# A change to a kernel

A Trainium2 kernel in raw Bass. Each change is traced through the code before it is run; then its result is given, and at the end why.

## The inputs

The reference program's inputs, by name, type and shape:

~~~text
L0_attn_x: float32 [4, 512, 128]
L0_attn_gamma: float32 [128]
L0_attn_beta: float32 [128]
L0_attn_Wg: float32 [128, 128]
L0_attn_bg: float32 [128]
L0_attn_Wc: float32 [128, 128]
L0_attn_bc: float32 [128]
L0_ffn_Wfc_s: float32 [128, 512]
L0_ffn_bfc_s: float32 [512]
L0_ffn_Wproj_s: float32 [512, 128]
L0_ffn_bproj_s: float32 [128]
L0_ffn_Wr: float32 [128, 8]
L0_ffn_Wfc: float32 [8, 128, 512]
L0_ffn_bfc: float32 [8, 512]
L0_ffn_Wproj: float32 [8, 512, 128]
L0_ffn_bproj: float32 [8, 128]
~~~

## The kernel

This version passes the check below. Parts that the changes do not touch are left out, as marked.

~~~python
from contextlib import ExitStack, contextmanager
import concourse.bass as bass
from concourse import mybir
F32 = mybir.dt.float32
F16 = mybir.dt.float16
I32 = mybir.dt.int32
BF16 = mybir.dt.bfloat16
ALU = mybir.AluOpType
ACT = mybir.ActivationFunctionType
AX = mybir.AxisListType
ds = bass.ds
P = 128
NB, T_SEQ, C = 4, 512, 128
N = NB * T_SEQ
NT = N // P
TG = T_SEQ // P
E = 8
HID = 512
J = HID // P
U = 4
G = -(-((2 * N + E * (P - 1)) // P) // U) * U
K = 2
KN = K * N
NC = K * NT
BODIES = G // U
AHEAD = 24
EPS = 1e-5
X_SCALE = 1024.0
TOP = 2.0 ** 14
TINY = 2.0 ** -40
BIG = 1e30
LAYERS = 2
assert G % U == 0 and C == P
def macaron(nc, x_in, gamma, beta, wg, bg, wc, bc, wfc_s, bfc_s, wproj_s, bproj_s, wr, wfc, bfc, wproj, bproj, out):
    x_rows = x_in.rearrange("b (t p) c -> p (b t) c", p=P)
    out_rows = out.rearrange("b (t p) c -> p (b t) c", p=P)
    xsplit_dram = [nc.dram_tensor(f"xsplit_{i}", (N, 2 * C), F16, kind="Internal").ap() for i in range(LAYERS)]
    routed_dram = [nc.dram_tensor(f"routed_{i}", (KN + G * P, C), F32, kind="Internal").ap() for i in range(LAYERS)]
    with ExitStack() as ctx:
        def sb(name, shape, dt=F32):
            return ctx.enter_context(nc.sbuf_tensor(name, shape, dt))
        def sem(name):
            return ctx.enter_context(nc.semaphore(name))
        ps = ctx.enter_context(nc.psum_tensor("ps", [P, 8 * 512], F32))
        def bank(b, n=512):
            return ps[:, b * 512:b * 512 + n]
        xs = sb("xs", [P, N])
        xn = sb("xn", [P, N])
        xatt = sb("xatt", [P, N])
        xsplit = sb("xsplit", [P, NT, 2, C], F16)
        xT = sb("xT", [P, 2, N], F16)
        xT32 = xT[:, :, :].bitcast(F32)
        wraw = sb("wraw", [P, 2 * (E + 1) * HID])
        w1raw = wraw[:, 0:(E + 1) * HID].rearrange("p (e h) -> p e h", e=E + 1)
        w2raw = wraw[:, (E + 1) * HID:].rearrange("p (e j c) -> p e j c", e=E + 1, j=J)
        w1 = sb("w1", [P, E + 1, 2, HID], F16)
        w2 = sb("w2", [P, E + 1, J, 2, C], F16)
        w1f = w1[:, :, :, :].rearrange("p e s h -> p (e s h)")
        w2f = w2[:, :, :, :, :].rearrange("p e j s c -> p (e j s c)")
        wr_raw = sb("wr_raw", [P, E])
        wr16 = sb("wr16", [P, 2, E], F16)
        b1rows = sb("b1rows", [(E + 1) * J, P])
        b1_rest = sb("b1_rest", [E * J, P])
        b1_parts = sb("b1_parts", [E * J, 3, P], BF16)
        b1_flat = sb("b1_flat", [3, E * HID], BF16)
        ones_bf = sb("ones_bf", [3, P], BF16)
        b1T = sb("b1T", [P, (E + 1) * J])
        b2rows = sb("b2rows", [E + 1, C])
        w_att_raw = sb("w_att_raw", [P, 2, C])
        w_att = sb("w_att", [P, 2, C])
        cols = sb("cols", [P, 4])
        half_bg = sb("half_bg", [P, 1])
        ident = sb("ident", [P, P])
        ident16 = sb("ident16", [P, P], F16)
        before = sb("before", [P, P], F16)
        ones16 = sb("ones16", [P, P], F16)
        ones_row = sb("ones_row", [4, P])
        rank8 = sb("rank8", [P, E])
        lane = sb("lane", [P, P], F16)
        slot_tile = sb("slot_tile", [P, G], F16)
        pair_no = sb("pair_no", [P, NC], F16)
        own_lane = sb("own_lane", [P, 1])
        carry = sb("carry", [P, E * NT])
# ... lines 84 to 99 left out
        scale_w = sb("scale_w", [P, 8])
        un = sb("un", [P, 8])
# ... lines 102 to 113 left out
        gatesT = sb("gatesT", [E + 1, N])
        used = sb("used", [P, E * NT], F16)
        upto = sb("upto", [P, E * NT])
        ahead = sb("ahead", [P, E * NT], F16)
        total = sb("total", [P, E], F16)
        tiles_i = sb("tiles_i", [P, 2, E], I32)
        tiles = sb("tiles", [P, E])
        tile_end = sb("tile_end", [P, E])
        tile_start = sb("tile_start", [P, E])
        ones8 = sb("ones8", [P, E])
        slot_of = sb("slot_of", [P, E * NT])
        slot_k = sb("slot_k", [P, K, NT * E])
        slot = sb("slot", [P, NC])
        slot_i = sb("slot_i", [P, 3, NC], I32)
        slot_g = sb("slot_g", [P, NC], F16)
        slot_p = sb("slot_p", [P, NC], F16)
        in_lane = sb("in_lane", [P, NC, P], F16)
        in_tile = sb("in_tile", [P, NC, G], F16)
        in_tile_id = sb("in_tile_id", [P, NC, 2, G], F16)
        held = sb("held", [P, 2, G])
        row_id = sb("row_id", [P, G])
        rt = sb("rt", [P, 5, G])
        ended = sb("ended", [P, G, E])
        gather_row = sb("gather_row", [P, G], I32)
        scatter_row = sb("scatter_row", [P, G], I32)
        tile_expert = sb("tile_expert", [P, G], I32)
        h_sh = sb("h_sh", [P, J, T_SEQ])
        hs_sh = sb("hs_sh", [P, 2, J, T_SEQ], F16)
        xg = sb("xg", [P, G * 2 * C], F16)
        routed = wraw[:, 0:K * N]
        xgT = sb("xgT", [P, 2, 2 * P], F16)
        h = h_sh[:, 0:2]
        hs = hs_sh[:, :, :, :].rearrange("p s j t -> p j s t")[:, 0:2]
        y_low = sb("y_low", [P, 2, C])
        y = sb("y", [P, U, C])
        att = wraw[:, K * N:K * N + 5 * 2 * T_SEQ].rearrange("p (k b t) -> p k b t", k=5, b=2)
        normT, zt, at_, bt, ht = (att[:, k] for k in range(5))
        zh = h_sh[:, 0:2]
        x_loaded = [sem(f"x_loaded_{g}") for g in range(NB)]
        small_loaded = sem("small_loaded")
        shared_loaded = sem("shared_loaded")
        routed_loaded = sem("routed_loaded")
        consts_made = sem("consts_made")
# ... lines 157 to 197 left out
        sh_up = sem("sh_up")
        sh_gelu = sem("sh_gelu")
        sh_high = sem("sh_high")
        sh_split = sem("sh_split")
        sh_down = sem("sh_down")
        gathered = [sem(f"gathered_{k}") for k in range(U)]
        scattered = [sem(f"scattered_{k}") for k in range(U)]
        xg_turned = sem("xg_turned")
        xgT_ready = sem("xgT_ready")
        b1_parts_ready = sem("b1_parts_ready")
        b1_flat_ready = sem("b1_flat_ready")
        h_slots_turned = sem("h_slots_turned")
        high_ready = sem("high_ready")
        y_low_ready = sem("y_low_ready")
        up_ready = sem("up_ready")
        gelu_ready = sem("gelu_ready")
        split_ready = sem("split_ready")
        down_ready = sem("down_ready")
        y_ready = sem("y_ready")
        routed_back = [sem(f"routed_back_{g}") for g in range(NB)]
# ... lines 218 to 229 left out
        SMALL = 10
        block = ctx.enter_context(nc.Block())
        class Steps:
            def __init__(self, eng, own_sem):
                self.eng, self.own_sem, self.count, self.moving = eng, own_sem, 0, 0
            def link(self, ins):
                ins.then_inc(self.own_sem, 1)
                self.count += 1
                self.eng.wait_ge(self.own_sem, self.moving + self.count)
            @contextmanager
            def loop(self, trips, links):
                start = self.count
                with self.eng.Fori(0, trips) as i:
                    self.moving = i * links
                    yield i
                self.moving = 0
                assert self.count == start + links, (self.count - start, links)
                self.count = start + trips * links
        @block.sync
        def _(sp):
            for g in range(NB):
                sp.dma_start(xs[:, g * T_SEQ:(g + 1) * T_SEQ].rearrange("p (t c) -> p t c", c=C),
                             x_rows[:, g * TG:(g + 1) * TG]).then_inc(x_loaded[g], 16)
            sp.dma_start(w1raw[:, E, :], wfc_s).then_inc(shared_loaded, 16)
            sp.dma_start(w2raw[:, E], wproj_s.rearrange("(j p) c -> p j c", p=P)).then_inc(shared_loaded, 16)
            for g in range(NB):
                sp.wait_ge(x_loaded[g], 16)
            sp.wait_ge(shared_loaded, 32)
            sp.dma_start(w1raw[:, 0:E], wfc.rearrange("e c h -> c e h")).then_inc(routed_loaded, 16)
            sp.dma_start(w2raw[:, 0:E], wproj.rearrange("e (j p) c -> p e j c", p=P)).then_inc(routed_loaded, 16)
            for layer in range(LAYERS):
                with sp.Fori(0, NB) as g:
                    sp.wait_ge(xsplit_ready, layer * NB + g + 1)
                    sp.dma_start(xsplit_dram[layer][ds(g * T_SEQ, T_SEQ), :].rearrange("(t p) c -> p t c", p=P),
                                 xsplit[:, ds(g * TG, TG)].rearrange("p t s c -> p t (s c)")).then_inc(xsplit_stored, 16)
                if layer == 0:
                    sp.wait_ge(b1_parts_ready, 1)
                    for s in range(3):
                        sp.dma_start(b1_flat[s:s + 1, :].rearrange("a (q c) -> a q c", c=P),
                                     b1_parts[:, s, :]).then_inc(b1_flat_ready, 16)
                for k in range(U):
                    sp.wait_ge(scattered[k], 16 * BODIES * (layer + 1))
                for g in range(NB):
                    for k in range(K):
                        sp.dma_start(routed[:, k * N + g * T_SEQ:k * N + (g + 1) * T_SEQ].rearrange(
                                         "p (t c) -> p t c", c=C),
                                     routed_dram[layer][k * N + g * T_SEQ:k * N + (g + 1) * T_SEQ, :].rearrange(
                                         "(t p) c -> p t c", p=P)).then_inc(routed_back[g], 16)
            with sp.Fori(0, NB) as g:
                sp.wait_ge(x_done, g + 1)
                sp.dma_start(out_rows[:, ds(g * TG, TG), :],
                             xs[:, ds(g * T_SEQ, T_SEQ)].rearrange("p (t c) -> p t c", c=C)).then_inc(out_stored, 16)
            sp.wait_ge(out_stored, 16 * NB)
            sp.wait_ge(xsplit_stored, 16 * NB * LAYERS)
        @block.gpsimd
        def _(pool):
            steps = Steps(pool, pool_step)
            pool.memset(ident[:, :], 0.0)
            pool.memset(before[:, :], 1.0)
            pool.memset(ones16[:, :], 1.0)
            pool.memset(ones_row[:, :], 1.0)
            pool.memset(ones8[:, :], 1.0)
            pool.memset(ones_bf[:, :], 1.0)
            pool.memset(carry[:, :], 1.0)
            pool.memset(minus_half[:, :, :], -0.5)
            pool.memset(peak[:, :], 0.0)
            pool.memset(gates[:, :, E:E + 1], 0.5)
            pool.iota(rank8[:, :], [[-1, E]], base=E, channel_multiplier=0, allow_small_or_imprecise_dtypes=True)
            pool.iota(lane[:, :], [[1, P]], base=0, channel_multiplier=0, allow_small_or_imprecise_dtypes=True)
            pool.iota(slot_tile[:, :], [[1, G]], base=0, channel_multiplier=0, allow_small_or_imprecise_dtypes=True)
            pool.iota(pair_no[:, :], [[1, NC]], base=1, channel_multiplier=0, allow_small_or_imprecise_dtypes=True)
            pool.iota(own_lane[:, :], [[0, 1]], base=0, channel_multiplier=1, allow_small_or_imprecise_dtypes=True)
            steps.link(pool.iota(spare_row[:, :], [[P, G]], base=KN + P, channel_multiplier=1,
# ... lines 303 to 309 left out
            def ln_rstd(layer, g):
                at = slice(g * TG, (g + 1) * TG)
                pool.wait_ge(var_ready, layer * NB + g + 1)
                steps.link(pool.tensor_scalar(veps[:, at], moments[:, at, 1], EPS, X_SCALE ** -2.0, ALU.add, ALU.mult))
                pool.tensor_tensor(rstd[:, at], veps[:, at], minus_half[:, 0], ALU.pow).then_inc(rstd_ready, 1)
            def att_rstd(g):
                at = slice(g * TG, (g + 1) * TG)
                pool.wait_ge(att_var_ready, g + 1)
                pool.tensor_tensor(att_r[:, :, at], att_q[:, :, at], minus_half[:, :, :], ALU.pow
                                   ).then_inc(att_rstd_ready, 1)
            for g in range(NB):
                ln_rstd(0, g)
            for layer in range(LAYERS):
# ... lines 323 to 326 left out
                def add_bias(g):
                    at = slice(g * T_SEQ, (g + 1) * T_SEQ)
                    pool.wait_ge(bias_moved, layer * NB + g + 1)
                    pool.tensor_tensor(xs[:, at], xs[:, at], xn[:, at], ALU.add).then_inc(bias_added, 1)
                add_bias(0)
                add_bias(1)
                pool.wait_ge(rows_ready, layer + 1)
                pool.wait_ge(xsplit_stored, 16 * NB * (layer + 1))
                def gather(i):
                    k, n = i % U, i // U
                    if layer * BODIES + n:
                        pool.wait_ge(gathered[k], 16 * (layer * BODIES + n))
                    pool.indirect_dma_start(
                        out=xg[:, i * 2 * C:(i + 1) * 2 * C], out_offset=None, in_=xsplit_dram[layer][:, :],
                        in_offset=bass.IndirectOffsetOnAxis(ap=gather_row[:, i:i + 1], axis=0),
                    ).then_inc(gathered[k], 16)
# ... lines 343 to 355 left out
                if layer == 0:
                    for s in range(NB + 2):
                        if 1 <= s <= NB:
                            at = slice((s - 1) * T_SEQ, s * T_SEQ)
                            pool.wait_ge(xatt_ready, s)
                            pool.tensor_tensor(xs[:, at], xs[:, at], xatt[:, at], ALU.add).then_inc(x_sum_ready, 1)
                        if s < NB:
                            att_rstd(s)
# ... lines 364 to 366 left out
        def _(act):
# ... lines 368 to 377 left out
            def ln_hi(layer, g):
                act.wait_ge(ln_ready, layer * NB + g + 1)
                act.copy(xsplit[:, g * TG:(g + 1) * TG, 0, :],
                         xn[:, g * T_SEQ:(g + 1) * T_SEQ].rearrange("p (t c) -> p t c", c=C)).then_inc(ln_high, 1)
            def move_xT(layer, g):
                act.wait_ge(xT_turned, layer * NB + g + 1)
                act.copy(xT32[:, :, g * (T_SEQ // 2):(g + 1) * (T_SEQ // 2)],
                         bank(4 + g % 2).rearrange("p (s t) -> p s t", s=2)).then_inc(xT_ready, 1)
# ... lines 386 to 390 left out
            for layer in range(LAYERS):
                def sh_act(g, j):
                    act.wait_ge(sh_up, layer * NB * J + g * J + j + 1)
                    act.activation(h_sh[:, j, :], bank(j), ACT.Gelu_apprx_tanh, scale=un[:, 0:1],
                                   bias=b1T[:, E * J + j:E * J + j + 1]).then_inc(sh_gelu, 1)
                def sh_hi(g, j):
                    if j < J - layer:
                        act.wait_ge(sh_gelu, layer * NB * J + g * J + j + 1)
                        act.activation(hs_sh[:, 0, j, :], h_sh[:, j, :], ACT.Identity,
                                       scale=scale_w[:, 2:3]).then_inc(sh_high, 1)
                def high_weights(which, q):
                    e = slice(q * E // NB, (q + 1) * E // NB)
                    act.wait_ge(scales_ready, 1)
                    if which == 0:
                        act.activation(w1[:, e, 0, :], w1raw[:, e], ACT.Identity,
                                       scale=scale_w[:, 4:5]).then_inc(weights_hi, 1)
                    else:
                        act.activation(w2[:, e, :, 0, :], w2raw[:, e], ACT.Identity,
                                       scale=scale_w[:, 5:6]).then_inc(weights_hi, 1)
                for j in range(3):
                    sh_act(0, j)
                    if j:
                        sh_hi(0, j - 1)
                act.wait_ge(gap_ready, layer + 1)
                act.activation(gap_tanh[:, :], gap[:, :], ACT.Tanh, scale=un[:, 5:6]).then_inc(gap_tanh_ready, 1)
                sh_act(0, 3)
                sh_hi(0, 2)
                sh_hi(0, 3)
                def move_gates(g):
                    act.wait_ge(gates_turned, layer * NB + g + 1)
                    act.copy(gatesT[:, g * T_SEQ:(g + 1) * T_SEQ], bank((7, 5, 5, 4)[g])[0:E + 1, :]
                             ).then_inc(gatesT_ready, 1)
                def move_bias(g):
                    act.wait_ge(bias_ready, layer * NB + g + 1)
                    act.copy(xn[:, g * T_SEQ:(g + 1) * T_SEQ], bank((4, 7, 7, 5)[g])).then_inc(bias_moved, 1)
# ... lines 426 to 430 left out
                for g in range(1, NB):
                    sh_act(g, 0)
                    for j in range(J):
                        if j + 1 < J:
                            sh_act(g, j + 1)
                        sh_hi(g, j)
                    if layer == 0 and g <= 2:
                        for q in range(NB):
                            high_weights(g - 1, q)
                def gelu(i, par):
                    act.wait_ge(up_ready, layer * G + i + 1)
                    act.activation(h[:, par, :], bank(par), ACT.Gelu_apprx_tanh,
                                   scale=un[:, 2:3]).then_inc(gelu_ready, 1)
                def high(i, par):
                    act.wait_ge(h_slots_turned, layer * G + i + 1)
                    act.activation(hs[:, par, 0, :], bank(2 + par), ACT.Identity,
                                   scale=scale_w[:, 6:7]).then_inc(high_ready, 1)
                def move_low(i, par):
                    act.wait_ge(down_ready, layer * G + i + 1)
                    act.copy(y_low[:, par, :], bank(4 + par)[:, C:2 * C]).then_inc(y_low_ready, 1)
                gelu(0, 0)
                gelu(1, 1)
                high(0, 0)
                with act.Fori(0, BODIES - 1) as n:
                    for k in range(U):
                        gelu(n * U + k + 2, k % 2)
# ... lines 457 to 464 left out
                if layer == 0:
                    for s in range(1, NB + 4):
# ... lines 467 to 476 left out
                        if s <= NB:
                            act.wait_ge(norm_turned, b + 1)
                            act.activation(normT[:, par], bank(0), ACT.Identity, scale=cols[:, 0:1],
                                           bias=cols[:, 1:2]).then_inc(normT_ready, 1)
                            act.wait_ge(gates_in, b + 1)
                            if b >= 2:
                                act.wait_ge(hT_ready, b - 1)
                            act.activation(zh[:, par], bank(1), ACT.Tanh, scale=0.5,
                                           bias=half_bg[:, 0:1]).then_inc(tanh_ready, 1)
                            act.wait_ge(tanh_ready, b + 1)
                            act.activation(zt[:, par], zh[:, par], ACT.Copy, scale=0.5, bias=0.5)
                            act.activation(at_[:, par], zh[:, par], ACT.Copy, scale=-0.5,
                                           bias=0.5).then_inc(z_ready, 1)
                        if 3 <= s < NB + 3:
                            ln_hi(1, s - 3)
        @block.vector
        def _(dve):
            steps = Steps(dve, dve_step)
            link = steps.link
            def add_stats(g):
                for t in range(g * TG, (g + 1) * TG):
                    ins = dve.bn_stats(bn[:, t, :], xs[:, t * C:(t + 1) * C])
                link(ins)
                for t in range(g * TG, (g + 1) * TG):
                    ins = dve.bn_aggr(moments[:, t, :], bn[:, t, :])
                return ins
            def normalize(dst, factor, g):
                for t in range(g * TG, (g + 1) * TG):
                    ins = dve.tensor_scalar(dst[:, t * C:(t + 1) * C], xs[:, t * C:(t + 1) * C], moments[:, t, 0:1],
                                            factor[:, t:t + 1], ALU.subtract, ALU.mult)
                return ins
            def ln_norm(layer, g):
                dve.wait_ge(rstd_ready, layer * NB + g + 1)
                normalize(xn, rstd, g).then_inc(ln_ready, 1)
            def ln_low(layer, g):
                dve.wait_ge(ln_high, layer * NB + g + 1)
                dve.tensor_tensor(xsplit[:, g * TG:(g + 1) * TG, 1, :],
                                  xn[:, g * T_SEQ:(g + 1) * T_SEQ].rearrange("p (t c) -> p t c", c=C),
                                  xsplit[:, g * TG:(g + 1) * TG, 0, :], ALU.subtract).then_inc(xsplit_ready, 1)
            def spread_peaks(n, first, rnd):
                dve.wait_ge(peaksT_ready, rnd)
                link(dve.tensor_reduce(peak_max[0:n, :], bank(7)[0:n, 0:P], AX.X, ALU.max))
                dve.tensor_scalar(peak_diag[0:n, 0:n], ident[0:n, 0:n], peak_max[0:n, 0:1], None,
                                  ALU.mult).then_inc(peak_diag_ready, 1)
                dve.wait_ge(peaks_spread, rnd)
                dve.tensor_copy(peak_all[:, first:first + n], bank(7, n))
                link(dve.tensor_copy(bound[:, first:first + n], bank(7, n)))
            def scales(c, n, u):
                at = slice(c, c + n)
                link(dve.scalar_tensor_tensor(bound[:, c + 2:c + 3], bound[:, c:c + 1], float(P), peak_all[:, 2:3],
                                              ALU.mult, ALU.add))
                link(dve.tensor_scalar(pow2[:, at].bitcast(I32), bound[:, at].bitcast(I32), 0x7F800000, None,
                                       ALU.bitwise_and))
                link(dve.tensor_scalar(pow2[:, at], pow2[:, at], TINY, None, ALU.max))
                dve.tensor_scalar(un[:, u:u + 1], pow2[:, c:c + 1], 1.0 / (TOP * X_SCALE), None, ALU.mult)
                dve.scalar_tensor_tensor(un[:, u + 1:u + 2], pow2[:, c + 2:c + 3], TOP ** -2.0, pow2[:, c + 1:c + 2],
                                         ALU.mult, ALU.mult)
                link(dve.reciprocal(inv[:, at], pow2[:, at]))
                link(dve.tensor_scalar(scale_w[:, at], inv[:, at], TOP, None, ALU.mult))
            def first_scales():
# ... lines 537 to 545 left out
                scales(0, 4, 0)
                dve.tensor_scalar(un[:, 4:5], un[:, 1:2], 0.5, None, ALU.mult)
                dve.tensor_scalar(un[:, 5:6], pow2[:, 3:4], 0.5 / (TOP * X_SCALE), None, ALU.mult)
                link(dve.tensor_scalar(wr16[:, 0, :], wr_raw[:, :], scale_w[:, 3:4], None, ALU.mult))
                dve.scalar_tensor_tensor(wr16[:, 1, :], wr_raw[:, :], scale_w[:, 3:4], wr16[:, 0, :], ALU.mult,
                                         ALU.subtract).then_inc(router_w_ready, 1)
                dve.tensor_scalar(half_bg[:, :], cols[:, 2:3], 0.5, None, ALU.mult)
                dve.wait_ge(att_w_turned, 1)
                dve.tensor_copy(b1T[:, :], bank(0, (E + 1) * J))
                link(dve.tensor_copy(w_att[:, :, :].rearrange("p k c -> p (k c)"), bank(1, 2 * C)))
            def split_shared():
                for raw, hi, lo, col in ((w1raw[:, E], w1[:, E, 0], w1[:, E, 1], 0),
                                         (w2raw[:, E], w2[:, E, :, 0], w2[:, E, :, 1], 1)):
                    link(dve.tensor_scalar(hi, raw, scale_w[:, col:col + 1], None, ALU.mult))
                    ins = dve.scalar_tensor_tensor(lo, raw, scale_w[:, col:col + 1], hi, ALU.mult, ALU.subtract)
                ins.then_inc(weights_split, 1)
            def routed_scales():
                spread_peaks(2, 4, 2)
                scales(4, 3, 2)
                dve.memset(pick[:, 2, 0:1], 0.0).then_inc(scales_ready, 1)
                link(dve.tensor_scalar(b1_rest[:, :], b1rows[0:E * J, :], scale_w[0:E * J, 4:5], X_SCALE, ALU.mult,
                                       ALU.mult))
                for s in range(3):
                    ins = dve.tensor_copy(b1_parts[:, s, :], b1_rest[:, :])
                    if s < 2:
                        link(ins)
                        link(dve.tensor_tensor(b1_rest[:, :], b1_rest[:, :], b1_parts[:, s, :], ALU.subtract))
                ins.then_inc(b1_parts_ready, 1)
            def choose(k, src):
                v = [pick[:, n, :].rearrange("p (t e) -> p t e", e=E) for n in range(2)]
                ranks = rank8[:, :].unsqueeze(1).broadcast_to([P, NT, E])
                link(dve.tensor_reduce(best[:, k, :], src, AX.X, ALU.max))
                link(dve.tensor_tensor(v[0], src, best[:, k, :].unsqueeze(2).broadcast_to([P, NT, E]), ALU.is_equal))
                link(dve.tensor_tensor(v[1], v[0], ranks, ALU.mult))
                link(dve.tensor_reduce(top_rank[:, :], v[1], AX.X, ALU.max))
                link(dve.tensor_tensor(chosen[:, k], ranks, top_rank[:, :].unsqueeze(2).broadcast_to([P, NT, E]),
                                       ALU.is_equal))
            def sh_lo(layer, g, j):
                if layer and j == J - 1:
                    dve.wait_ge(sh_gelu, layer * NB * J + g * J + j + 1)
                    link(dve.tensor_scalar(hs_sh[:, 0, j, :], h_sh[:, j, :], scale_w[:, 2:3], None, ALU.mult))
                else:
                    dve.wait_ge(sh_high, layer * NB * J + g * (J - layer) + j + 1)
                dve.scalar_tensor_tensor(hs_sh[:, 1, j, :], h_sh[:, j, :], scale_w[:, 2:3], hs_sh[:, 0, j, :],
                                         ALU.mult, ALU.subtract).then_inc(sh_split, 1)
            def sh_add(layer, g):
                at = slice(g * T_SEQ, (g + 1) * T_SEQ)
                dve.wait_ge(bias_added, layer * NB + g + 1)
                dve.wait_ge(sh_down, layer * NB + g + 1)
                dve.scalar_tensor_tensor(xs[:, at], bank(4 + g % 2), un[:, 4:5], xs[:, at], ALU.mult, ALU.add)
            def low_weights(which, q):
                e = slice(q * E // NB, (q + 1) * E // NB)
                dve.wait_ge(weights_hi, which * NB + q + 1)
                if which == 0:
                    return dve.scalar_tensor_tensor(w1[:, e, 1, :], w1raw[:, e], scale_w[:, 4:5], w1[:, e, 0, :],
                                                    ALU.mult, ALU.subtract)
                return dve.scalar_tensor_tensor(w2[:, e, :, 1, :], w2raw[:, e], scale_w[:, 5:6], w2[:, e, :, 0, :],
                                                ALU.mult, ALU.subtract)
# ... lines 604 to 617 left out
            def route(layer):
# ... lines 619 to 625 left out
                choose(1, logits2[:, :, :])
                dve.tensor_tensor(gap[:, :], best[:, 1, :], best[:, 0, :], ALU.subtract).then_inc(gap_ready, 1)
                link(dve.tensor_tensor(used[:, :].rearrange("p (e t) -> p t e", e=E), chosen[:, 0], chosen[:, 1],
                                       ALU.add))
                link(dve.tensor_tensor_scan(upto[:, :], carry[:, :], used[:, :], 0.0, ALU.mult, ALU.add))
                dve.tensor_copy(total[:, :].unsqueeze(2), upto[:, :].rearrange("p (e t) -> p e t", e=E)[:, :, NT - 1:NT])
                dve.tensor_tensor(ahead[:, :], upto[:, :], used[:, :], ALU.subtract).then_inc(used_ready, 1)
                make_gates(layer)
                sh_lo(layer, 0, 0)
# ... lines 635 to 674 left out
                link(dve.scalar_tensor_tensor(rt[:, 2, :], rt[:, 0, :], 0.0, spare_row[:, :], ALU.is_lt, ALU.mult))
                dve.tensor_tensor(scatter_row[:, :], rt[:, 0, :], rt[:, 2, :], ALU.add)
                link(dve.tensor_tensor(rt[:, 3, :], rt[:, 0, :], rt[:, 1, :], ALU.add))
                dve.tensor_scalar(gather_row[:, :], rt[:, 3, :], 0.0, None, ALU.max).then_inc(rows_ready, 1)
                link(dve.tensor_tensor(ended[:, :, :], slot_tile[:, :].unsqueeze(2).broadcast_to([P, G, E]),
                                       tile_end[:, :].unsqueeze(1).broadcast_to([P, G, E]), ALU.is_ge))
                link(dve.tensor_reduce(rt[:, 4, :], ended[:, :, :], AX.X, ALU.add))
                dve.tensor_scalar(tile_expert[:, :], rt[:, 4, :], float(E - 1), None, ALU.min
                                  ).then_inc(experts_ready, 1)
            def make_gates(layer):
                dve.wait_ge(gap_tanh_ready, layer + 1)
                dve.tensor_scalar(gate[:, 0, :], gap_tanh[:, :], -0.25, 0.25, ALU.mult, ALU.add)
                link(dve.tensor_scalar(gate[:, 1, :], gap_tanh[:, :], 0.25, 0.25, ALU.mult, ALU.add))
                for k in range(K):
                    ins = dve.tensor_tensor(gates_k[:, k], chosen[:, k],
                                            gate[:, k, :].unsqueeze(2).broadcast_to([P, NT, E]), ALU.mult)
                link(ins)
                dve.tensor_tensor(gates[:, :, 0:E], gates_k[:, 0], gates_k[:, 1], ALU.add).then_inc(gates_ready, 1)
            def routed_tiles(layer):
                def move_xg(i, par):
                    dve.wait_ge(xg_turned, layer * G + i + 1)
                    dve.tensor_copy(xgT[:, par, :], bank(6 + par, P).bitcast(F16)).then_inc(xgT_ready, 1)
                def low(i, par):
                    dve.wait_ge(high_ready, layer * G + i + 1)
                    dve.scalar_tensor_tensor(hs[:, par, 1, :], bank(2 + par), scale_w[:, 6:7], hs[:, par, 0, :],
                                             ALU.mult, ALU.subtract).then_inc(split_ready, 1)
                def sum_y(i, k, sent):
                    if sent is not None:
                        dve.wait_ge(scattered[k], 16 * sent)
                    dve.wait_ge(y_low_ready, layer * G + i + 1)
                    dve.tensor_tensor(y[:, k, :], bank(4 + k % 2, C), y_low[:, k % 2, :], ALU.add).then_inc(y_ready, 1)
                def body(n, sent):
                    for k in range(U):
                        i = n * U + k
                        if not isinstance(n, int) or i + 3 < G:
                            move_xg(i + 3, (k + 1) % 2)
                        if not isinstance(n, int) or i + 1 < G:
                            low(i + 1, (k + 1) % 2)
                        sum_y(i, k, sent)
                for i in range(3):
                    move_xg(i, i % 2)
                low(0, 0)
                body(0, layer * BODIES if layer else None)
                with dve.Fori(1, BODIES - 1) as n:
                    body(n, layer * BODIES + n)
                body(BODIES - 1, layer * BODIES + BODIES - 1)
            def combine(layer, g):
                dve.wait_ge(routed_back[g], 16 * K * (layer + 1))
                for k in range(K):
                    for t in range(g * TG, (g + 1) * TG):
                        at = slice(t * C, (t + 1) * C)
                        ins = dve.scalar_tensor_tensor(xs[:, at], routed[:, k * N + t * C:k * N + (t + 1) * C],
                                                       gate_un[:, k, t:t + 1], xs[:, at], ALU.mult, ALU.add)
                    if k == 0:
                        link(ins)
                return ins
            def att_stats(g):
                at = slice(g * TG, (g + 1) * TG)
                link(add_stats(g))
                dve.tensor_scalar(att_q[:, 0, at], moments[:, at, 1], EPS, None, ALU.add)
                link(dve.tensor_scalar(att_v[:, 0, at], moments[:, at, 1], EPS, None, ALU.add))
                link(dve.reciprocal(att_v[:, 1, at], att_v[:, 0, at]))
                link(dve.tensor_tensor(att_v[:, 2, at], moments[:, at, 1], att_v[:, 1, at], ALU.mult))
                dve.tensor_scalar(att_q[:, 1, at], att_v[:, 2, at], EPS, None, ALU.add).then_inc(att_var_ready, 1)
            def gru():
                for s in range(NB + 4):
                    if 1 <= s <= NB:
                        dve.wait_ge(att_rstd_ready, s)
                        normalize(xatt, att_r[:, 0], s - 1).then_inc(xatt_ready, 1)
                    if 2 <= s < NB + 2:
                        b, par = s - 2, s % 2
# ... lines 746 to 751 left out
                        dve.tensor_tensor_scan(ht[:, par], at_[:, par], bt[:, par], 0.0, ALU.mult,
                                               ALU.add).then_inc(hT_ready, 1)
                    if s < NB:
                        link(combine(0, s))
# ... lines 756 to 767 left out
            def routed_peaks():
                dve.wait_ge(routed_loaded, 32)
                dve.tensor_reduce(peak[:, 4:5], w1raw[:, 0:E].rearrange("p e h -> p (e h)"), AX.X, ALU.max,
                                  apply_absolute_value=True)
                dve.tensor_reduce(peak[:, 5:6], w2raw[:, 0:E].rearrange("p e j c -> p (e j c)"), AX.X, ALU.max,
                                  apply_absolute_value=True).then_inc(peaks_ready, 1)
# ... lines 774 to 797 left out
        def _(pe):
            def transpose_peaks(n, first, rnd):
                pe.wait_ge(peaks_ready, rnd)
                pe.transpose(bank(7)[0:n, 0:P], peak[:, first:first + n], ident[:, :]).then_inc(peaksT_ready, 1)
                pe.wait_ge(peak_diag_ready, rnd)
                pe.matmul(bank(7, n), ones_row[0:n, :], peak_diag[0:n, 0:n], start=True,
                          stop=True).then_inc(peaks_spread, 1)
            def three(out, wh, wl, xh, xl, first, last):
                pe.matmul(out, wh, xh, start=first, stop=False, skip_group_check=True)
                pe.matmul(out, wh, xl, start=False, stop=False, skip_group_check=True)
                return pe.matmul(out, wl, xh, start=False, stop=last, skip_group_check=True)
            regs = [pe.alloc_register(f"expert_{k}") for k in range(U + 3)]
            pe.wait_ge(consts_made, 1)
            def prepare_weights():
                transpose_peaks(4, 0, 1)
                pe.wait_ge(small_loaded, 16 * (SMALL + 1))
                pe.transpose(bank(0, (E + 1) * J), b1rows[:, :], ident[0:(E + 1) * J, 0:(E + 1) * J])
                pe.transpose(bank(1)[:, 0:C], w_att_raw[:, 0], ident[:, :])
                pe.transpose(bank(1)[:, C:2 * C], w_att_raw[:, 1], ident[:, :]).then_inc(att_w_turned, 1)
            def turn_x(layer, g):
                pe.wait_ge(xsplit_ready, layer * NB + g + 1)
                if g >= 2:
                    pe.wait_ge(xT_ready, layer * NB + g - 1)
                for s in range(2):
                    for t in range(TG):
                        ins = pe.transpose(bank(4 + g % 2).bitcast(F16)[:, s * T_SEQ + t * P:s * T_SEQ + (t + 1) * P],
                                           xsplit[:, g * TG + t, s, :], ident16[:, :])
                ins.then_inc(xT_turned, 1)
            def router(layer, g):
                pe.wait_ge(xT_ready, layer * NB + g + 1)
                for t in range(g * TG, (g + 1) * TG):
                    at = slice(t * 2 * E, (t + 1) * 2 * E)
                    pe.matmul(bank(7)[:, at], xT[:, 0, t * P:(t + 1) * P], wr16[:, :, :].rearrange("p s e -> p (s e)"),
                              start=True, stop=False)
                    ins = pe.matmul(bank(7)[:, at], xT[:, 1, t * P:(t + 1) * P],
                                    wr16[:, :, :].rearrange("p s e -> p (s e)"), start=False, stop=True)
                ins.then_inc(logits_ready, 1)
# ... lines 835 to 840 left out
            for layer in range(LAYERS):
                def sh_first(g, j):
                    three(bank(j), w1[:, E, 0, j * P:(j + 1) * P], w1[:, E, 1, j * P:(j + 1) * P],
                          xT[:, 0, g * T_SEQ:(g + 1) * T_SEQ], xT[:, 1, g * T_SEQ:(g + 1) * T_SEQ], True, True
                          ).then_inc(sh_up, 1)
                def sh_second(g, j):
                    pe.wait_ge(sh_split, layer * NB * J + g * J + j + 1)
                    for t in range(TG):
                        hh, hl = (hs_sh[:, s, j, t * P:(t + 1) * P] for s in range(2))
                        ins = three(bank(4 + g % 2)[:, t * C:(t + 1) * C], hh, hl, w2[:, E, j, 0], w2[:, E, j, 1],
                                    j == 0 and t == 0, j == J - 1)
                    if j == J - 1:
                        ins.then_inc(sh_down, 1)
                def turn_gates(g, b):
                    for t in range(TG):
                        ins = pe.transpose(bank(b)[0:E + 1, t * P:(t + 1) * P], gates[:, g * TG + t, :], ident[:, :])
                    ins.then_inc(gates_turned, 1)
                def gate_biases(g, b):
                    pe.wait_ge(gatesT_ready, layer * NB + g + 1)
                    for t in range(TG):
                        ins = pe.matmul(bank(b)[:, t * P:(t + 1) * P],
                                        gatesT[:, (g * TG + t) * P:(g * TG + t + 1) * P], b2rows[:, :], start=True,
                                        stop=True)
                    ins.then_inc(bias_ready, 1)
                def held_pairs():
                    pe.wait_ge(pair_ids_ready, layer + 1)
                    pe.wait_ge(lane_ids_ready, layer + 1)
                    for n in range(NC):
                        if n % (NC // 2) == 0:
                            pe.wait_ge(in_lane_ready, layer * 2 + n // (NC // 2) + 1)
                        ins = pe.matmul(bank(6, 2 * G), in_lane[:, n, :], in_tile_id[:, n].rearrange("p s g -> p (s g)"),
                                        start=(n == 0), stop=(n == NC - 1))
                    ins.then_inc(held_ready, 1)
# ... lines 874 to 877 left out
                pe.wait_ge(used_ready, layer + 1)
                pe.matmul(bank(6, P), before[:, :], used[:, :], start=True, stop=False)
                pe.matmul(bank(6, P), ones16[:, :], ahead[:, :], start=False, stop=True)
                pe.matmul(bank(6)[:, P:P + E], ones16[:, :], total[:, :], start=True, stop=True).then_inc(rank_ready, 1)
                pe.wait_ge(gates_ready, layer + 1)
# ... lines 883 to 889 left out
                pe.wait_ge(bias_moved, layer * NB + 2)
                gate_biases(2, 7)
                gate_biases(3, 5)
                for g in range(NB):
                    if g == 1:
                        pe.wait_ge(bias_moved, layer * NB + NB)
                    if layer == 0 and g == 1:
                        transpose_peaks(2, 4, 2)
                    for j in range(J):
                        if g == 0 and j == 3:
                            held_pairs()
                        sh_second(g, j)
                        if g + 1 < NB:
                            sh_first(g + 1, j)
                def turn(i, k, sent):
                    pe.wait_ge(gathered[k % U], 16 * (layer * BODIES + sent))
                    for s in range(2):
                        ins = pe.transpose(bank(6 + k % 2, P).bitcast(F16)[:, s * P:(s + 1) * P],
                                           xg[:, ds(i * 2 * C + s * C, C)], ident16[:, :])
                    ins.then_inc(xg_turned, 1)
                def up(i, par, e):
                    pe.wait_ge(xgT_ready, layer * G + i + 1)
                    wh, wl = (w1f[:, ds(e * (2 * HID) + s * HID, HID)] for s in range(2))
                    xh, xl = xgT[:, par, 0:P], xgT[:, par, P:2 * P]
                    pe.matmul(bank(par), xh, wh, start=True, stop=False)
                    pe.matmul(bank(par), xl, wh, start=False, stop=False)
                    pe.matmul(bank(par), xh, wl, start=False, stop=False)
                    pe.matmul(bank(par), ones_bf[:, :], b1_flat[:, ds(e * HID, HID)], start=False,
                              stop=True).then_inc(up_ready, 1)
                def turn_h(i, par):
                    pe.wait_ge(gelu_ready, layer * G + i + 1)
                    for j in range(J):
                        ins = pe.transpose(bank(2 + par)[:, j * P:(j + 1) * P], h[:, par, j * P:(j + 1) * P],
                                           ident[:, :])
                    ins.then_inc(h_slots_turned, 1)
                def down(i, par, e):
                    pe.wait_ge(split_ready, layer * G + i + 1)
                    for j in range(J):
                        hh, hl = (hs[:, par, s, j * P:(j + 1) * P] for s in range(2))
                        at = e * (2 * HID) + j * 2 * C
                        pe.matmul(bank(4 + par, 2 * C), hh, w2f[:, ds(at, 2 * C)], start=(j == 0), stop=False,
                                  skip_group_check=True)
                        ins = pe.matmul(bank(4 + par, C), hl, w2f[:, ds(at, C)], start=False, stop=(j == J - 1),
                                        skip_group_check=True)
                    ins.then_inc(down_ready, 1)
                def expert_regs(first, n, regs):
                    pe.load(regs[0:n], tile_expert[0:1, ds(first, n)])
                    return [pe.snap(r, min_val=0, max_val=E - 1) for r in regs[0:n]]
                pe.wait_ge(experts_ready, layer + 1)
                if layer == 0:
                    pe.wait_ge(b1_flat_ready, 16 * 3)
                    pe.wait_ge(weights_low, 1)
                e = expert_regs(0, 3, regs)
                turn(0, 0, 1)
                turn(1, 1, 1)
                up(0, 0, e[0])
                turn(2, 2, 1)
                up(1, 1, e[1])
                turn_h(0, 0)
                turn(3, 3, 1)
                up(2, 0, e[2])
                with pe.Fori(0, BODIES - 1) as n:
                    e = expert_regs(n * U, U + 3, regs)
                    for k in range(U):
                        turn_h(n * U + k + 1, (k + 1) % 2)
                        down(n * U + k, k % 2, e[k])
                        turn(n * U + k + 4, k, n + 2)
                        up(n * U + k + 3, (k + 1) % 2, e[k + 3])
                e = expert_regs(G - U, U, regs)
                for k in range(U):
                    i = G - U + k
# ... lines 961 to 993 left out
_INS = ["L0_attn_x", "L0_attn_gamma", "L0_attn_beta", "L0_attn_Wg", "L0_attn_bg", "L0_attn_Wc", "L0_attn_bc",
        "L0_ffn_Wfc_s", "L0_ffn_bfc_s", "L0_ffn_Wproj_s", "L0_ffn_bproj_s", "L0_ffn_Wr", "L0_ffn_Wfc", "L0_ffn_bfc",
        "L0_ffn_Wproj", "L0_ffn_bproj"]
def kernel(**inputs):
# ... lines 998 to 1002 left out
    for name in _INS:
        a = np.ascontiguousarray(inputs[name])
        arrays[f"in_{name}"] = a
        args.append(nc.dram_tensor(f"in_{name}", a.shape, mybir.dt.from_np(a.dtype), kind="ExternalInput").ap())
    out = nc.dram_tensor("out_x", (NB, T_SEQ, C), F32, kind="ExternalOutput").ap()
# ... lines 1008 to 1011 left out
~~~

## The check

Each version is built for the chip and then run in the instruction-level simulator with its race detector on. The run must end, and the outputs must be finite and agree with the reference within bounds. A version can fail by a data race, a semaphore race, a deadlock, NaN or inf, wrong values, a read of memory that it has not written, or a refusal by the build. The simulator fills memory that was never written with NaN and refuses most reads of bytes that still belong to an earlier tile.

## Change 1, to the kernel above

~~~diff
--- before.py
+++ after.py
@@ -4,7 +4,6 @@
 F32 = mybir.dt.float32
 F16 = mybir.dt.float16
 I32 = mybir.dt.int32
-BF16 = mybir.dt.bfloat16
 ALU = mybir.AluOpType
 ACT = mybir.ActivationFunctionType
 AX = mybir.AxisListType
@@ -46,7 +45,6 @@
             return ps[:, b * 512:b * 512 + n]
         xs = sb("xs", [P, N])
         xn = sb("xn", [P, N])
-        xatt = sb("xatt", [P, N])
         xsplit = sb("xsplit", [P, NT, 2, C], F16)
         xT = sb("xT", [P, 2, N], F16)
         xT32 = xT[:, :, :].bitcast(F32)
@@ -60,10 +58,7 @@
         wr_raw = sb("wr_raw", [P, E])
         wr16 = sb("wr16", [P, 2, E], F16)
         b1rows = sb("b1rows", [(E + 1) * J, P])
-        b1_rest = sb("b1_rest", [E * J, P])
-        b1_parts = sb("b1_parts", [E * J, 3, P], BF16)
-        b1_flat = sb("b1_flat", [3, E * HID], BF16)
-        ones_bf = sb("ones_bf", [3, P], BF16)
+        b1_all = sb("b1_all", [P, E * HID])
         b1T = sb("b1T", [P, (E + 1) * J])
         b2rows = sb("b2rows", [E + 1, C])
         w_att_raw = sb("w_att_raw", [P, 2, C])
@@ -127,7 +122,6 @@
         slot_i = sb("slot_i", [P, 3, NC], I32)
         slot_g = sb("slot_g", [P, NC], F16)
         slot_p = sb("slot_p", [P, NC], F16)
-        in_lane = sb("in_lane", [P, NC, P], F16)
         in_tile = sb("in_tile", [P, NC, G], F16)
         in_tile_id = sb("in_tile_id", [P, NC, 2, G], F16)
         held = sb("held", [P, 2, G])
@@ -140,10 +134,13 @@
         h_sh = sb("h_sh", [P, J, T_SEQ])
         hs_sh = sb("hs_sh", [P, 2, J, T_SEQ], F16)
         xg = sb("xg", [P, G * 2 * C], F16)
+        in_lane = xg[:, 0:NC * P].rearrange("p (n l) -> p n l", n=NC)
+        xatt = xg[:, 0:2 * N].bitcast(F32)
         routed = wraw[:, 0:K * N]
         xgT = sb("xgT", [P, 2, 2 * P], F16)
         h = h_sh[:, 0:2]
         hs = hs_sh[:, :, :, :].rearrange("p s j t -> p j s t")[:, 0:2]
+        up_sum = h_sh[:, 2:4]
         y_low = sb("y_low", [P, 2, C])
         y = sb("y", [P, U, C])
         att = wraw[:, K * N:K * N + 5 * 2 * T_SEQ].rearrange("p (k b t) -> p k b t", k=5, b=2)
@@ -204,8 +201,8 @@
         scattered = [sem(f"scattered_{k}") for k in range(U)]
         xg_turned = sem("xg_turned")
         xgT_ready = sem("xgT_ready")
-        b1_parts_ready = sem("b1_parts_ready")
-        b1_flat_ready = sem("b1_flat_ready")
+        b1_loaded = sem("b1_loaded")
+        sum_ready = sem("sum_ready")
         h_slots_turned = sem("h_slots_turned")
         high_ready = sem("high_ready")
         y_low_ready = sem("y_low_ready")
@@ -257,16 +254,13 @@
             sp.wait_ge(shared_loaded, 32)
             sp.dma_start(w1raw[:, 0:E], wfc.rearrange("e c h -> c e h")).then_inc(routed_loaded, 16)
             sp.dma_start(w2raw[:, 0:E], wproj.rearrange("e (j p) c -> p e j c", p=P)).then_inc(routed_loaded, 16)
+            sp.dma_start(b1_all[:, :], bfc.rearrange("(a e) h -> a (e h)", a=1).broadcast_to([P, E * HID])
+                         ).then_inc(b1_loaded, 16)
             for layer in range(LAYERS):
                 with sp.Fori(0, NB) as g:
                     sp.wait_ge(xsplit_ready, layer * NB + g + 1)
                     sp.dma_start(xsplit_dram[layer][ds(g * T_SEQ, T_SEQ), :].rearrange("(t p) c -> p t c", p=P),
                                  xsplit[:, ds(g * TG, TG)].rearrange("p t s c -> p t (s c)")).then_inc(xsplit_stored, 16)
-                if layer == 0:
-                    sp.wait_ge(b1_parts_ready, 1)
-                    for s in range(3):
-                        sp.dma_start(b1_flat[s:s + 1, :].rearrange("a (q c) -> a q c", c=P),
-                                     b1_parts[:, s, :]).then_inc(b1_flat_ready, 16)
                 for k in range(U):
                     sp.wait_ge(scattered[k], 16 * BODIES * (layer + 1))
                 for g in range(NB):
@@ -289,7 +283,6 @@
             pool.memset(ones16[:, :], 1.0)
             pool.memset(ones_row[:, :], 1.0)
             pool.memset(ones8[:, :], 1.0)
-            pool.memset(ones_bf[:, :], 1.0)
             pool.memset(carry[:, :], 1.0)
             pool.memset(minus_half[:, :, :], -0.5)
             pool.memset(peak[:, :], 0.0)
@@ -438,9 +431,8 @@
                         for q in range(NB):
                             high_weights(g - 1, q)
                 def gelu(i, par):
-                    act.wait_ge(up_ready, layer * G + i + 1)
-                    act.activation(h[:, par, :], bank(par), ACT.Gelu_apprx_tanh,
-                                   scale=un[:, 2:3]).then_inc(gelu_ready, 1)
+                    act.wait_ge(sum_ready, layer * G + i + 1)
+                    act.activation(h[:, par, :], up_sum[:, par, :], ACT.Gelu_apprx_tanh).then_inc(gelu_ready, 1)
                 def high(i, par):
                     act.wait_ge(h_slots_turned, layer * G + i + 1)
                     act.activation(hs[:, par, 0, :], bank(2 + par), ACT.Identity,
@@ -492,6 +484,7 @@
         @block.vector
         def _(dve):
             steps = Steps(dve, dve_step)
+            regs = [dve.alloc_register(f"dve_expert_{k}") for k in range(U)]
             link = steps.link
             def add_stats(g):
                 for t in range(g * TG, (g + 1) * TG):
@@ -563,14 +556,6 @@
                 spread_peaks(2, 4, 2)
                 scales(4, 3, 2)
                 dve.memset(pick[:, 2, 0:1], 0.0).then_inc(scales_ready, 1)
-                link(dve.tensor_scalar(b1_rest[:, :], b1rows[0:E * J, :], scale_w[0:E * J, 4:5], X_SCALE, ALU.mult,
-                                       ALU.mult))
-                for s in range(3):
-                    ins = dve.tensor_copy(b1_parts[:, s, :], b1_rest[:, :])
-                    if s < 2:
-                        link(ins)
-                        link(dve.tensor_tensor(b1_rest[:, :], b1_rest[:, :], b1_parts[:, s, :], ALU.subtract))
-                ins.then_inc(b1_parts_ready, 1)
             def choose(k, src):
                 v = [pick[:, n, :].rearrange("p (t e) -> p t e", e=E) for n in range(2)]
                 ranks = rank8[:, :].unsqueeze(1).broadcast_to([P, NT, E])
@@ -694,6 +679,13 @@
                 def move_xg(i, par):
                     dve.wait_ge(xg_turned, layer * G + i + 1)
                     dve.tensor_copy(xgT[:, par, :], bank(6 + par, P).bitcast(F16)).then_inc(xgT_ready, 1)
+                def add_b1(i, par, e):
+                    dve.wait_ge(up_ready, layer * G + i + 1)
+                    dve.scalar_tensor_tensor(up_sum[:, par, :], bank(par), un[:, 2:3], b1_all[:, ds(e * HID, HID)],
+                                             ALU.mult, ALU.add).then_inc(sum_ready, 1)
+                def expert_regs(first, n):
+                    dve.load(regs[0:n], tile_expert[0:1, ds(first, n)])
+                    return [dve.snap(r, min_val=0, max_val=E - 1) for r in regs[0:n]]
                 def low(i, par):
                     dve.wait_ge(high_ready, layer * G + i + 1)
                     dve.scalar_tensor_tensor(hs[:, par, 1, :], bank(2 + par), scale_w[:, 6:7], hs[:, par, 0, :],
@@ -704,16 +696,27 @@
                     dve.wait_ge(y_low_ready, layer * G + i + 1)
                     dve.tensor_tensor(y[:, k, :], bank(4 + k % 2, C), y_low[:, k % 2, :], ALU.add).then_inc(y_ready, 1)
                 def body(n, sent):
+                    last = isinstance(n, int) and n == BODIES - 1
+                    e = expert_regs(n * U + 2, U - 2 if last else U)
                     for k in range(U):
                         i = n * U + k
-                        if not isinstance(n, int) or i + 3 < G:
-                            move_xg(i + 3, (k + 1) % 2)
-                        if not isinstance(n, int) or i + 1 < G:
+                        if not last or k + 2 < U:
+                            add_b1(i + 2, k % 2, e[k])
+                        if not last or k + 1 < U:
                             low(i + 1, (k + 1) % 2)
                         sum_y(i, k, sent)
-                for i in range(3):
-                    move_xg(i, i % 2)
+                        if not last:
+                            move_xg(i + 4, k % 2)
+                if layer == 0:
+                    dve.wait_ge(b1_loaded, 16)
+                e = expert_regs(0, 2)
+                move_xg(0, 0)
+                move_xg(1, 1)
+                add_b1(0, 0, e[0])
+                move_xg(2, 0)
+                add_b1(1, 1, e[1])
                 low(0, 0)
+                move_xg(3, 1)
                 body(0, layer * BODIES if layer else None)
                 with dve.Fori(1, BODIES - 1) as n:
                     body(n, layer * BODIES + n)
@@ -896,7 +899,7 @@
                     if layer == 0 and g == 1:
                         transpose_peaks(2, 4, 2)
                     for j in range(J):
-                        if g == 0 and j == 3:
+                        if g == 0 and j == 1:
                             held_pairs()
                         sh_second(g, j)
                         if g + 1 < NB:
@@ -913,9 +916,7 @@
                     xh, xl = xgT[:, par, 0:P], xgT[:, par, P:2 * P]
                     pe.matmul(bank(par), xh, wh, start=True, stop=False)
                     pe.matmul(bank(par), xl, wh, start=False, stop=False)
-                    pe.matmul(bank(par), xh, wl, start=False, stop=False)
-                    pe.matmul(bank(par), ones_bf[:, :], b1_flat[:, ds(e * HID, HID)], start=False,
-                              stop=True).then_inc(up_ready, 1)
+                    pe.matmul(bank(par), xh, wl, start=False, stop=True).then_inc(up_ready, 1)
                 def turn_h(i, par):
                     pe.wait_ge(gelu_ready, layer * G + i + 1)
                     for j in range(J):
@@ -937,7 +938,6 @@
                     return [pe.snap(r, min_val=0, max_val=E - 1) for r in regs[0:n]]
                 pe.wait_ge(experts_ready, layer + 1)
                 if layer == 0:
-                    pe.wait_ge(b1_flat_ready, 16 * 3)
                     pe.wait_ge(weights_low, 1)
                 e = expert_regs(0, 3, regs)
                 turn(0, 0, 1)
~~~

### Trace

1. Hunks in order.
   - `BF16`, `xatt`, `b1_rest`, `b1_parts`, `b1_flat`, `ones_bf` and `in_lane` go as separate tensors.
   - `b1_all` [128, 4096] fp32 is added.
   - `in_lane` and `xatt` become views of `xg`. `up_sum` is `h_sh[:, 2:4]`.
   - Semaphores `b1_loaded` and `sum_ready` replace `b1_parts_ready` and `b1_flat_ready`.
   - SP loads `b1_all` by a broadcast DMA; its three b1_flat stores and their wait go.
   - Pool drops one memset.
   - ACT `gelu` waits `sum_ready` and reads `up_sum` instead of PSUM.
   - DVE gets registers, loses the b1 split, gains `add_b1` and `expert_regs`, and reorders `body` and its prelude.
   - PE moves `held_pairs` from j==3 to j==1, drops the bias matmul and drops a wait.

2. Shapes. NT=16, NC=32, and G = -((-5112)//128 // 4)*4 = 40, so `xg` is 10240 fp16 wide. `in_lane` takes 32*128 = 4096 and `xatt` 2*2048 = 4096; both fit. Space per partition: +16384 against 8192+512+768+8192+256+8192 removed, which shrinks the total.

3. `b1_all`: who writes it before the first read? The SP DMA adds 16 to `b1_loaded`, which no other printed line touches, and DVE does `dve.wait_ge(b1_loaded, 16)` before the first `add_b1`. The Trainium skill's DMA page says the full 16 means all data landed. The source repeats through a zero step, which that page allows for a source. Each partition receives the whole row of E*HID; partitions of `bank(par)` are tokens and columns are HID, so the row broadcast is the right layout.

4. Values. Formerly gelu(un2*(acc + b1*scale_w4*X_SCALE)), with scale_w4 = TOP/pow2 and un2 = pow2/(TOP*X_SCALE). Now `up_sum` = acc*un2 + b1, then gelu without scale. The two are equal. The instruction has one PSUM input and one SBUF input, which the PSUM page permits; the output is fp32 in SBUF. `stop=True` moves to the third matmul, and start remains on the first.

5. Does DVE read `tile_expert` safely? `expert_regs` loads what DVE itself wrote, with no wait on `experts_ready`. The Trainium skill's VectorE page warns that same-engine read-after-write needs a semaphore. Later DVE instructions that signal and are waited on stand between: the printed `sh_add` waits `sh_down`, which PE raises after `sh_second` waits `sh_split` of a later `sh_lo`; in layer 0 `routed_scales` also links, behind PE's g==1 transpose; in layer 1 `sh_lo` links. VectorE is FIFO, so completion of a later instruction covers the earlier one. The exact call order lies in left-out lines, but held_pairs runs in g=0 while `sh_down` reaches 4 only at g=3. A small residue of doubt stays here.

6. Expert indices. Prelude e = tiles 0,1. body(0) loads 2..5 and uses e[k] for tile k+2. Middle n=4 loads 18..21 for add_b1(18..21). n=8 loads 34..37; n=9 loads two, 38 and 39, used at k=0,1. All are in range of 40.

7. Trip counts. move_xg: 0..3 in the prelude, then 4n+4..4n+7 for n=0..8, ending at 39. add_b1: 0,1, then to 39. low: 0, then 1..39. sum_y: 0..39. Parities match, since U is even.

8. Deadlock by hand. PE: turn0, turn1, up0, turn2, up1, turn_h0, turn3, up2, then turn_h1, down0, turn4, up3. DVE: move0, move1, add0, move2, add1, low0, move3, add2, low1, sum0, move4, add3.
   - up0 needs move0; add0 needs up0; turn_h0 needs gelu0, hence add0.
   - up1 needs only move1; add1 then lets gelu1 and high0 run, so low0 is reached.
   - turn3 follows turn_h0, then move3. up2 has move2; add2 follows.
   - turn_h1 has gelu1, then high1 feeds low1; down0 has low0; sum0 follows `move_low(0)`; move4 has turn4; up3 has move3; add3 proceeds.
   - Middle: add6 needs up6, which needs move6 (earlier) and down3, which needs low3 (earlier).
   - Last: add38 needs up38, issued at n=8, k=3; add39 needs up39 in the partly omitted PE tail, which sits after low37 and sum36 on DVE.

   No cycle in the printed part.

9. Overwrites in the pipeline.
   - `up_sum[par]`: add_b1(m) overwrites what gelu(m-2) reads. up(m) follows turn_h(m-2), which waits gelu(m-2): closed by `pe.wait_ge(gelu_ready, ...)`.
   - `bank(par)`: up(m) follows gelu(m-2), which waited add_b1(m-2).
   - `xgT[par]`: move_xg(m) follows add_b1(m-2), which waited up(m-2).
   - Banks 6 and 7: turn(4) follows up2, which waited move2; turn(3) follows up1.
   - Bank 4+par: down(2) waits low(2), after sum_y(0) in DVE order.
   - `y_low`: same chain.
   - `h[par]`: gelu(m) follows up(m), after turn_h(m-2).

10. `up_sum` against the shared expert: could ACT still read `h_sh[:,2]` or `[:,3]`? `sh_lo` waits `sh_high`, or computes the high part itself in layer 1 at j=3, and precedes the tiles on DVE. Layer 1's `sh_act` waits for `sh_up`, which PE raises after `turn_h` has waited `gelu_ready` for layer 0's gelu reads. No gap shows.

11. `in_lane` over `xg`. Gather of a layer waits `rows_ready`, which DVE computes from the held pairs, after PE's matmuls over `in_lane`. In layer 1 `in_lane` depends on slots, hence on the layer-1 router, hence on all x sums. `xatt` is written after `combine` waits `routed_back`, thus after all scatters, downs and turns of layer 0. Pool's read of `xatt` raises `x_sum_ready`, which the new x and its statistics must follow. The writers of `in_lane` and parts of gru are left out; the data flow orders them.

12. `held_pairs` at j==1: it waits on ids and `in_lane`. sh_second(0,0) and sh_first(1,0) are before it. `sh_lo(0,1..3)` need only ACT's `sh_hi(0,*)`, or in layer 1 at j=3 its `sh_act(0,3)`, whose sh_first(0,*) precede. Only a DVE or ACT step needing sh_first(1,1) ahead of `in_lane` could block it; that lies in omitted route lines and nothing printed suggests it. Bank 6 was read before slots existed.

13. Removed waits. `b1_flat_ready` and `b1_parts_ready` leave with their data. `scale_w` and `un` remain covered by links inside `scales`.

14. Forecast: no printed line yields a fault. The riskiest new access is add_b1 overwriting `up_sum[par]` while gelu reads it, closed by turn_h's wait on `gelu_ready` before up(m). Leftover doubt: DVE's load of `tile_expert` and the moved held_pairs, both touching omitted lines. A pass is expected.

Verdict before the run: it passes the check (chance of passing: 83 in 100).

### Result

The version passed the check.

## Why change 1 passed

A near version deadlocked:

~~~text
DeadlockException: Deadlock detected!
simulate(): machine quiescent with 15 timeline(s) still parked — deadlock:
  Core 0: ACT waits for DVE, DVE waits for ACT.
  The program has branches, so an instruction said to be still to come may never run.
  Core 0: ACT is stuck at I-1042 (Activation, kernel.py:435): sum_ready (Sem165) is 2 and must be >= 3. DVE I-1642 (TensorScalarPtr, kernel.py:684) would add 1, but comes 2 instructions after I-1640, where DVE is stuck; 21 more instructions would add to it.
[cut]
~~~

From that version to this one:

~~~diff
--- before.py
+++ after.py
@@ -701,8 +701,8 @@
                     for k in range(U):
                         i = n * U + k
+                        if not last or k + 2 < U:
+                            add_b1(i + 2, k % 2, e[k])
                         if not last or k + 1 < U:
                             low(i + 1, (k + 1) % 2)
-                        if not last or k + 2 < U:
-                            add_b1(i + 2, k % 2, e[k])
                         sum_y(i, k, sent)
                         if not last:
~~~

The decisive place is the cycle between DVE and ACT at the first trip.

ACT's order is printed: `gelu(0, 0)`, `gelu(1, 1)`, `high(0, 0)`, then a loop that opens with `gelu(n * U + k + 2, k % 2)`. So gelu(2) precedes high(1) on ACT, wherever the left-out lines place high(1). gelu(2) waits for `sum_ready` >= 3, which is add_b1(2); low(1) waits for `high_ready` >= 2, which is high(1).

The passing `body` calls `add_b1(i + 2, k % 2, e[k])` before `low(i + 1, (k + 1) % 2)`. add_b1(2) needs only up(2), which PE issues in its prelude after move_xg(2), so sum_ready reaches 3, gelu(2) runs, high(1) follows and low(1) opens.

The near version called low first. Its message shows ACT waiting for `sum_ready` at 2, needing 3, while DVE sits at I-1640, two instructions before I-1642, which would add 1. I-1640 is likely low(1) or its wait; the message does not name it. ACT and DVE each run their queue in order, so a DVE producer placed behind a consumer of ACT's later output closes a ring.

On a chip. No chip run of this version is shown, and a pass in the simulator leaves that open.

The trace in hindsight. The forecast was right. Step 8 came closest: it lists add2 before low1, the order that matters. It wrote "gelu1, then high1 feeds low1" without setting gelu(2) before high(1) on ACT, so it never showed why add2 must lead. Step 14 then named the `up_sum` overwrite as the riskiest access instead.

Step 2 miscopied the formula: "-((-5112)//128 // 4)*4". The code floors 5112//128 to 39 first, then rounds up to 40; G is still 40. The other numbers recount correctly.

Steps 5 and 12 rested partly on left-out lines. The result settles in the simulator the doubts about the `tile_expert` load and the moved `held_pairs`.

To carry over. When a stage moves from one engine to another in a software pipeline, write out the queues of the engine that takes it and of the engines that feed or consume it for the first trip and check that each producer stands ahead of any wait that depends, through another queue, on that producer.
